# Bounded attention pass: score, bias and exponent tile layouts regrouped by head pair, and the output projection moved within the row loop

A Trainium2 kernel in Tile, reviewed for correctness before it was run.

## The reference

~~~python
import numpy as np
import jax
import jax.numpy as jnp
def _softmax(x, axis=-1):
    return jax.nn.softmax(x, axis=axis)
def _gelu(x):
    return jax.nn.gelu(x, approximate=True)
def _silu(x):
    return jax.nn.silu(x)
def _sigmoid(x):
    return jax.nn.sigmoid(x)
def _layernorm(x, axis=-1, eps=1e-5):
    m = jnp.mean(x, axis=axis, keepdims=True)
    v = jnp.var(x, axis=axis, keepdims=True)
    return (x - m) / jnp.sqrt(v + eps)
def _scatter_add(tgt, idx, src, axis=0):
    return tgt.at[idx].add(src)
def _segment_sum(src, seg, n):
    return jax.ops.segment_sum(src, seg, n)
kernel_name = 'mk_conv_preact_d4_conv_nhwc128_365630'
def setup_inputs(seed: int = 0):
    np.random.seed(seed)
    _w = jnp.asarray
    def _rec_inputs():
        import jax
        import jax.numpy as jnp
        _gk = jax.random.key(seed)
        x = 7.22e-05 + 1 * jax.random.normal(jax.random.fold_in(_gk, 1), (1, 256, 256, 128), jnp.float32)
        return x
    x = _rec_inputs()
    def _L0_conv_setup():
        import jax, jax.numpy as jnp
        import numpy as np
        H = 4
        C = 32
        CZ = 128
        N = 256
        B = 1
        EPS = 1e-05
        key = jax.random.key(seed)
        ks = jax.random.split(key, 8)
        hc = H * C
        return {'z': jax.random.normal(ks[0], (B, N, N, CZ), dtype=jnp.float32), 'ln_scale': jnp.ones((CZ,), dtype=jnp.float32), 'ln_bias': jnp.zeros((CZ,), dtype=jnp.float32), 'Wq': jax.random.normal(ks[1], (CZ, hc), dtype=jnp.float32) * 0.02, 'Wk': jax.random.normal(ks[2], (CZ, hc), dtype=jnp.float32) * 0.02, 'Wv': jax.random.normal(ks[3], (CZ, hc), dtype=jnp.float32) * 0.02, 'Wb': jax.random.normal(ks[4], (CZ, H), dtype=jnp.float32) * 0.02, 'Wg': jax.random.normal(ks[5], (CZ, hc), dtype=jnp.float32) * 0.02, 'Wo': jax.random.normal(ks[6], (hc, CZ), dtype=jnp.float32) * 0.02}
    _L0_conv_all = _L0_conv_setup()
    _L0_conv_in = {k: v for k, v in _L0_conv_all.items() if k in ('ln_scale', 'ln_bias', 'Wq', 'Wk', 'Wv', 'Wb', 'Wg', 'Wo', )}
    del _L0_conv_all
    def _L1_conv_setup():
        import jax, jax.numpy as jnp
        import numpy as np
        B, H, W, C, K, T = (16, 128, 128, 64, 7, 16)
        C2 = 2 * C
        def _pad_and_fft(kr, ki, h, w, k):
            kern = kr + 1j * ki
            ph = (h - k) // 2
            pw = (w - k) // 2
            padded = jnp.pad(kern, ((0, 0), (ph, h - k - ph), (pw, w - k - pw)))
            return jnp.fft.fft2(padded, axes=(-2, -1))
        key = jax.random.key(seed)
        ks = jax.random.split(key, 12)
        d = {'x_ri': jax.random.normal(ks[0], (B, H, W, C2), jnp.float32), 'Wf': jax.random.normal(ks[1], (C2, C2), jnp.float32) * 0.05, 'bf': jnp.zeros((C2,), jnp.float32), 'Wi': jax.random.normal(ks[2], (C2, C2), jnp.float32) * 0.05, 'bi': jnp.zeros((C2,), jnp.float32), 'Wd': jax.random.normal(ks[3], (C2, C2), jnp.float32) * 0.05, 'bd': jnp.zeros((C2,), jnp.float32), 'A_real': jax.random.normal(ks[4], (C, K, K), jnp.float32) * 0.02, 'A_imag': jax.random.normal(ks[5], (C, K, K), jnp.float32) * 0.02, 'B_real': jax.random.normal(ks[6], (C, K, K), jnp.float32) * 0.02, 'B_imag': jax.random.normal(ks[7], (C, K, K), jnp.float32) * 0.02}
        return d
    _L1_conv_all = _L1_conv_setup()
    _L1_conv_in = {k: v for k, v in _L1_conv_all.items() if k in ('Wf', 'bf', 'Wi', 'bi', 'Wd', 'bd', 'A_real', 'A_imag', 'B_real', 'B_imag', )}
    del _L1_conv_all
    def _L2_conv_setup():
        import jax, jax.numpy as jnp
        import numpy as np
        D_PAIR = 128
        D_HIDDEN = 128
        EPS = 1e-05
        def layer_norm(x, w, b):
            mu = jnp.mean(x, axis=-1, keepdims=True)
            var = jnp.var(x, axis=-1, keepdims=True)
            return (x - mu) * jax.lax.rsqrt(var + EPS) * w + b
        key = jax.random.key(seed)
        ks = jax.random.split(key, 8)
        B, N, D, H = (1, 512, D_PAIR, D_HIDDEN)
        pair = jax.random.normal(ks[0], (B, N, N, D), dtype=jnp.float32)
        p_in_w = jax.random.normal(ks[1], (2 * H, D), dtype=jnp.float32) / np.sqrt(D)
        g_in_w = jax.random.normal(ks[2], (2 * H, D), dtype=jnp.float32) / np.sqrt(D)
        p_out_w = jax.random.normal(ks[3], (D, H), dtype=jnp.float32) / np.sqrt(H)
        g_out_w = jax.random.normal(ks[4], (D, D), dtype=jnp.float32) / np.sqrt(D)
        ln_in_w = jnp.ones((D,), jnp.float32)
        ln_in_b = jnp.zeros((D,), jnp.float32)
        ln_out_w = jnp.ones((H,), jnp.float32)
        ln_out_b = jnp.zeros((H,), jnp.float32)
        return {'pair': pair, 'ln_in_w': ln_in_w, 'ln_in_b': ln_in_b, 'p_in_w': p_in_w, 'g_in_w': g_in_w, 'ln_out_w': ln_out_w, 'ln_out_b': ln_out_b, 'p_out_w': p_out_w, 'g_out_w': g_out_w}
    _L2_conv_all = _L2_conv_setup()
    _L2_conv_in = {k: v for k, v in _L2_conv_all.items() if k in ('ln_in_w', 'ln_in_b', 'p_in_w', 'g_in_w', 'ln_out_w', 'ln_out_b', 'p_out_w', 'g_out_w', )}
    del _L2_conv_all
    def _L3_conv_setup():
        import jax, jax.numpy as jnp
        import numpy as np
        KSIZE, CIN, COUT = (3, 128, 128)
        OFF_X, OFF_Y = (1, 1)
        B, H, W_ = (8, 256, 256)
        key = jax.random.key(seed)
        k_in, k_w = jax.random.split(key)
        inputs = jax.random.normal(k_in, (B, H, W_, CIN), dtype=jnp.float32)
        kernel = jnp.zeros((KSIZE, KSIZE, CIN, COUT), dtype=jnp.float32)
        kernel = kernel.at[OFF_X, OFF_Y].set(jnp.ones((CIN, COUT), dtype=jnp.float32))
        bias = jnp.zeros((COUT,), dtype=jnp.float32)
        Wd = jax.random.normal(k_w, (COUT, COUT), dtype=jnp.float32) * (1.0 / np.sqrt(COUT))
        return {'inputs': inputs, 'kernel': kernel, 'bias': bias, 'W': Wd}
    _L3_conv_all = _L3_conv_setup()
    _L3_conv_in = {k: v for k, v in _L3_conv_all.items() if k in ('kernel', 'bias', 'W', )}
    del _L3_conv_all
    return {
        "x": x,
        "L0_conv_ln_scale": _L0_conv_in["ln_scale"],
        "L0_conv_ln_bias": _L0_conv_in["ln_bias"],
        "L0_conv_Wq": _L0_conv_in["Wq"],
        "L0_conv_Wk": _L0_conv_in["Wk"],
        "L0_conv_Wv": _L0_conv_in["Wv"],
        "L0_conv_Wb": _L0_conv_in["Wb"],
        "L0_conv_Wg": _L0_conv_in["Wg"],
        "L0_conv_Wo": _L0_conv_in["Wo"],
        "L1_conv_Wf": _L1_conv_in["Wf"],
        "L1_conv_bf": _L1_conv_in["bf"],
        "L1_conv_Wi": _L1_conv_in["Wi"],
        "L1_conv_bi": _L1_conv_in["bi"],
        "L1_conv_Wd": _L1_conv_in["Wd"],
        "L1_conv_bd": _L1_conv_in["bd"],
        "L1_conv_A_real": _L1_conv_in["A_real"],
        "L1_conv_A_imag": _L1_conv_in["A_imag"],
        "L1_conv_B_real": _L1_conv_in["B_real"],
        "L1_conv_B_imag": _L1_conv_in["B_imag"],
        "L2_conv_ln_in_w": _L2_conv_in["ln_in_w"],
        "L2_conv_ln_in_b": _L2_conv_in["ln_in_b"],
        "L2_conv_p_in_w": _L2_conv_in["p_in_w"],
        "L2_conv_g_in_w": _L2_conv_in["g_in_w"],
        "L2_conv_ln_out_w": _L2_conv_in["ln_out_w"],
        "L2_conv_ln_out_b": _L2_conv_in["ln_out_b"],
        "L2_conv_p_out_w": _L2_conv_in["p_out_w"],
        "L2_conv_g_out_w": _L2_conv_in["g_out_w"],
        "L3_conv_kernel": _L3_conv_in["kernel"],
        "L3_conv_bias": _L3_conv_in["bias"],
        "L3_conv_W": _L3_conv_in["W"],
    }
def reference(x, L0_conv_ln_scale, L0_conv_ln_bias, L0_conv_Wq, L0_conv_Wk, L0_conv_Wv, L0_conv_Wb, L0_conv_Wg, L0_conv_Wo, L1_conv_Wf, L1_conv_bf, L1_conv_Wi, L1_conv_bi, L1_conv_Wd, L1_conv_bd, L1_conv_A_real, L1_conv_A_imag, L1_conv_B_real, L1_conv_B_imag, L2_conv_ln_in_w, L2_conv_ln_in_b, L2_conv_p_in_w, L2_conv_g_in_w, L2_conv_ln_out_w, L2_conv_ln_out_b, L2_conv_p_out_w, L2_conv_g_out_w, L3_conv_kernel, L3_conv_bias, L3_conv_W):
    import jax
    import jax.numpy as jnp
    def _L0_conv_ref(z, ln_scale, ln_bias, Wq, Wk, Wv, Wb, Wg, Wo):
        import jax, jax.numpy as jnp
        import numpy as np
        H = 4
        C = 32
        CZ = 128
        N = 256
        B = 1
        EPS = 1e-05
        b, n = (z.shape[0], z.shape[1])
        mu = jnp.mean(z, axis=-1, keepdims=True)
        var = jnp.mean(jnp.square(z - mu), axis=-1, keepdims=True)
        zn = (z - mu) * jax.lax.rsqrt(var + EPS) * ln_scale + ln_bias
        q = (zn @ Wq).reshape(b, n, n, H, C)
        k = (zn @ Wk).reshape(b, n, n, H, C)
        v = (zn @ Wv).reshape(b, n, n, H, C)
        bias = zn @ Wb
        g = jax.nn.sigmoid(zn @ Wg).reshape(b, n, n, H, C)
        scores = jnp.einsum('bijhd,bikhd->bijkh', q, k) * (1.0 / C ** 0.5)
        scores = scores + bias[:, None, :, :, :]
        a = jax.nn.softmax(scores, axis=-2)
        o = jnp.einsum('bijkh,bikhd->bijhd', a, v)
        o = (g * o).reshape(b, n, n, H * C)
        return o @ Wo
    def _L1_conv_ref(x_ri, Wf, bf, Wi, bi, Wd, bd, A_real, A_imag, B_real, B_imag):
        import jax, jax.numpy as jnp
        import numpy as np
        B, H, W, C, K, T = (16, 128, 128, 64, 7, 16)
        C2 = 2 * C
        def _pad_and_fft(kr, ki, h, w, k):
            kern = kr + 1j * ki
            ph = (h - k) // 2
            pw = (w - k) // 2
            padded = jnp.pad(kern, ((0, 0), (ph, h - k - ph), (pw, w - k - pw)))
            return jnp.fft.fft2(padded, axes=(-2, -1))
        b, h, w, c2 = x_ri.shape
        c = c2 // 2
        k = A_real.shape[-1]
        forget_gate = jax.nn.sigmoid(x_ri @ Wf + bf + 2.0)
        input_gate = jax.nn.sigmoid(x_ri @ Wi + bi)
        delta = jax.nn.softplus(x_ri @ Wd + bd) * 0.1
        A_f = _pad_and_fft(A_real, A_imag, h, w, k)
        B_f = _pad_and_fft(B_real, B_imag, h, w, k)
        A_ri = jnp.concatenate([A_f.real, A_f.imag], 0).transpose(1, 2, 0)[None]
        B_ri = jnp.concatenate([B_f.real, B_f.imag], 0).transpose(1, 2, 0)[None]
        Ar, Ai = (A_ri[..., :c], A_ri[..., c:])
        mag = jnp.sqrt(Ar ** 2 + Ai ** 2 + 1e-08)
        scale = 0.95 * jax.nn.sigmoid(mag) / (mag + 1e-08)
        Ar = Ar * scale
        Ai = Ai * scale
        Br, Bi_ = (B_ri[..., :c], B_ri[..., c:])
        x_r, x_i = (x_ri[..., :c], x_ri[..., c:])
        Bx_r = Br * x_r - Bi_ * x_i
        Bx_i = Br * x_i + Bi_ * x_r
        inp_r = delta[..., :c] * input_gate[..., :c] * Bx_r
        inp_i = delta[..., c:] * input_gate[..., c:] * Bx_i
        fg_r, fg_i = (forget_gate[..., :c], forget_gate[..., c:])
        def step(h_state, _):
            h_r, h_i = h_state
            Ah_r = Ar * h_r - Ai * h_i
            Ah_i = Ar * h_i + Ai * h_r
            return ((fg_r * Ah_r + inp_r, fg_i * Ah_i + inp_i), None)
        h0 = (jnp.zeros_like(x_r), jnp.zeros_like(x_i))
        (h_r, h_i), _ = jax.lax.scan(step, h0, None, length=T)
        return jnp.concatenate([h_r, h_i], axis=-1)
    def _L2_conv_ref(pair, ln_in_w, ln_in_b, p_in_w, g_in_w, ln_out_w, ln_out_b, p_out_w, g_out_w):
        import jax, jax.numpy as jnp
        import numpy as np
        D_PAIR = 128
        D_HIDDEN = 128
        EPS = 1e-05
        def layer_norm(x, w, b):
            mu = jnp.mean(x, axis=-1, keepdims=True)
            var = jnp.var(x, axis=-1, keepdims=True)
            return (x - mu) * jax.lax.rsqrt(var + EPS) * w + b
        H = D_HIDDEN
        L = pair.shape[1]
        pair_norm = layer_norm(pair, ln_in_w, ln_in_b)
        p = jnp.einsum('bijd,hd->bijh', pair_norm, p_in_w)
        g = jax.nn.sigmoid(jnp.einsum('bijd,hd->bijh', pair_norm, g_in_w))
        left = g[..., :H] * p[..., :H]
        right = g[..., H:] * p[..., H:]
        out = jnp.einsum('bikd,bjkd->bijd', left, right / jnp.float32(L))
        out = layer_norm(out, ln_out_w, ln_out_b)
        out = jnp.einsum('bijh,dh->bijd', out, p_out_w)
        gate = jax.nn.sigmoid(jnp.einsum('bijd,ed->bije', pair_norm, g_out_w))
        return gate * out
    def _L3_conv_ref(inputs, kernel, bias, W):
        import jax, jax.numpy as jnp
        import numpy as np
        KSIZE, CIN, COUT = (3, 128, 128)
        OFF_X, OFF_Y = (1, 1)
        B, H, W_ = (8, 256, 256)
        img = jax.lax.conv_general_dilated(inputs, kernel, window_strides=(1, 1), padding='SAME', dimension_numbers=('NHWC', 'HWIO', 'NHWC')) + bias
        return jnp.einsum('bhwc,co->bhwo', img, W)
    def _gn(v, G=32, eps=1e-5):
        B_, H_, W_, C_ = v.shape
        g = v.reshape(B_, H_, W_, G, C_ // G)
        m = jnp.mean(g, axis=(1, 2, 4), keepdims=True)
        s = jnp.var(g, axis=(1, 2, 4), keepdims=True)
        return ((g - m) / jnp.sqrt(s + eps)).reshape(v.shape)
    def _ln_c(v, eps=1e-6):
        m = jnp.mean(v, axis=-1, keepdims=True)
        s = jnp.var(v, axis=-1, keepdims=True)
        return (v - m) / jnp.sqrt(s + eps)
    def _ln_t(v, eps=1e-5):
        m = jnp.mean(v, axis=-1, keepdims=True)
        s = jnp.var(v, axis=-1, keepdims=True)
        return (v - m) / jnp.sqrt(s + eps)
    def _to_tokens(v):
        B_, H_, W_, C_ = v.shape
        return v.reshape(B_, H_ * W_, C_)
    def _from_tokens(t, like):
        return t.reshape(like.shape)
    x = x + _L0_conv_ref(_gn(x), L0_conv_ln_scale, L0_conv_ln_bias, L0_conv_Wq, L0_conv_Wk, L0_conv_Wv, L0_conv_Wb, L0_conv_Wg, L0_conv_Wo)
    x = x + _L1_conv_ref(_gn(x), L1_conv_Wf, L1_conv_bf, L1_conv_Wi, L1_conv_bi, L1_conv_Wd, L1_conv_bd, L1_conv_A_real, L1_conv_A_imag, L1_conv_B_real, L1_conv_B_imag)
    x = x + _L2_conv_ref(_gn(x), L2_conv_ln_in_w, L2_conv_ln_in_b, L2_conv_p_in_w, L2_conv_g_in_w, L2_conv_ln_out_w, L2_conv_ln_out_b, L2_conv_p_out_w, L2_conv_g_out_w)
    x = x + _L3_conv_ref(_gn(x), L3_conv_kernel, L3_conv_bias, L3_conv_W)
    return x
~~~

## The kernel before

This version failed with a data race:

~~~text
PsumBankConflict: PSUM bank conflict (core 0): PE WRITE(sc_3736) and the earlier PE WRITE(sc_3736) both use PSUM bank 2, partitions 0-31, and nothing orders them: the earlier instruction is PE instruction #1071 and engine PE is only synchronized with PE instructions through #1065. PSUM collision: two Tensor Engine matmuls from different row tiles (stationary operands at SBUF partitions 0 and 32, tiling mode 32x128) write the same PSUM bank quadrant (partitions 0-127 and 0-127) without ordering. The PE array runs different row tiles of one tiling mode concurrently; on trn2 this is NRT error 1004 (PSUM_COLLISION) at 4 or more fp32 columns per matmul and silently wrong sums at 1-2 columns. Order the two with a semaphore wait, or put them on different banks. (neuron-cc's scheduler fences such pairs, in a pass concourse does not run; Tile serializes the accesses to each PSUM bank.)
Prior Instruction I-3737 :  PE Matmult out=[dt.float32@sc_3736_set:[[1024, 128], [1, 256]]] in=[dt.float32@tq_3698_set:[[512, 32], [1, 256]], dt.float32@tk_3702_set:[[512, 32], [1, 128]]] start_tensor_calc=True stop_tensor_calc=True tile_size=(32, 128) tile_position=(0, 0) 
Current Instruction I-3738 :  PE Matmult out=[dt.float32@sc_3736_set+256:[[1024, 128], [1, 256]]] in=[dt.float32@tq_3698_set+16384:[[512, 32], [1, 256]], dt.float32@tk_3702_set+16384:[[512, 32], [1, 128]]] start_tensor_calc=True stop_tensor_calc=True tile_size=(32, 128) tile_position=(32, 0) 
~~~

Parts that the change does not touch are left out, as marked.

~~~python
import math
from contextlib import ExitStack
import numpy as np
import concourse.bass as bass
from concourse import mybir
from concourse._compat import with_exitstack
F32 = mybir.dt.float32
AF = mybir.ActivationFunctionType
ALU = mybir.AluOpType
AX = mybir.AxisListType
PSUM = bass.MemoryType.PSUM
DRAM = bass.MemoryType.DRAM
NOSYNC = mybir.DependencyInfo(mybir.DependencyClass.NoSync, mybir.DependencyReason.DATA)
P = 128
N = 256
NPIX = N * N
NCH = NPIX // 512
NH, HD = 4, 32
KS = 7
HC = P // 2
LN_EPS = 1e-5
LN_EXP = "natural_log_exp_and_others"
EXP_TANH = "exp_and_others"
class Kernel:
# ... lines 25 to 28 left out
    def chain(self, key, ins):
        prev = self.last.get(key)
        if prev is not None:
            self.tc.add_manual_dep(ins.ins, prev, NOSYNC, reason=key)
# ... lines 33 to 40 left out
    def column(self, pool, src, name):
        t = pool.tile([src.shape[0], 1], F32, name=name)
        self.nc.sync.dma_start(t, src.rearrange("(c o) -> c o", o=1))
        return t
    def load(self, pool, src, name):
        t = pool.tile(list(src.shape), F32, name=name)
        self.nc.sync.dma_start(t, src)
        return t
    def group_affine(self, pool, psum, stats, group, tag):
        nc = self.nc
        mv = pool.tile([P, 2], F32, name=f"mv{tag}")
        nc.vector.bn_aggr(mv, stats)
        pm = psum.tile([P, 2], F32, name=f"pm{tag}", tag="gn")
        self.mm(pm[:, 0:1], group, mv[:, 0:1])
        mg = pool.tile([P, 1], F32, name=f"mg{tag}")
        nc.vector.tensor_copy(mg, pm[:, 0:1])
        d = pool.tile([P, 1], F32, name=f"gd{tag}")
        nc.vector.tensor_sub(d, mv[:, 0:1], mg)
        v = pool.tile([P, 1], F32, name=f"gv{tag}")
        nc.vector.scalar_tensor_tensor(v, d, d, mv[:, 1:2], ALU.mult, ALU.add)
        pv = psum.tile([P, 2], F32, name=f"pv{tag}", tag="gn")
        self.mm(pv[:, 0:1], group, v)
        sd = pool.tile([P, 1], F32, name=f"sd{tag}")
        self.chain("table", self.act(sd, pv[:, 0:1], AF.Sqrt, bias=self.eps))
        ab = pool.tile([P, 2], F32, name=f"ab{tag}")
# ... lines 66 to 68 left out
    def centering(self, pool, psum, ab, tag):
        lc = pool.tile([P, P], F32, name=f"lc{tag}")
        self.nc.vector.tensor_scalar_mul(lc, self.cmat, ab[:, 0:1])
        pc = psum.tile([P, 2], F32, name=f"pc{tag}", tag="gn")
        self.mm(pc[:, 0:1], self.cmat, ab[:, 1:2])
        cb = pool.tile([P, 1], F32, name=f"cb{tag}")
        self.nc.vector.tensor_copy(cb, pc[:, 0:1])
        return lc, cb
    def layer_norm(self, out, src, lc, cb, work, psum, key):
        nc = self.nc
        n = src.shape[-1]
        zc = psum.tile([P, n], F32, name="zc", tag="zc")
        self.mm(zc, lc, src)
        sq = work.tile([P, n], F32, name="sq", tag="sq")
        self.act(sq, zc, AF.Square, bias=cb)
        var = psum.tile([P, n], F32, name="var", tag="var")
        self.mm(var, self.omat, sq)
        rs = work.tile([P, n], F32, name="rs", tag="rs")
        self.chain(key, self.act(rs, var, AF.Ln, bias=self.eps))
        self.chain(key, self.act(rs, rs, AF.Exp, scale=-0.5))
        nc.vector.scalar_tensor_tensor(out, zc, cb, rs, ALU.add, ALU.mult)
    def constants(self, pool):
        nc = self.nc
# ... lines 92 to 96 left out
        self.eps = pool.tile([P, 1], F32, name="eps")
        nc.vector.memset(self.eps, LN_EPS)
        self.eps8 = pool.tile([P, 1], F32, name="eps8")
        nc.vector.memset(self.eps8, 1e-8)
        self.zero = pool.tile([P, 1], F32, name="zero")
        nc.vector.memset(self.zero, 0.0)
        self.one = pool.tile([P, 1], F32, name="one")
        nc.vector.memset(self.one, 1.0)
    def transpose_in(self, xT, stats):
        nc, tc = self.nc, self.tc
        x = self.i["x"].rearrange("b h w c -> (b h w) c")
        with ExitStack() as c:
            io = c.enter_context(tc.tile_pool(name="p0", bufs=3))
            ps = c.enter_context(tc.tile_pool(name="p0s", bufs=3, space=PSUM))
            for b in range(NPIX // 1024):
                xin = io.tile([P, 8, P], F32, name="xin")
                nc.sync.dma_start(xin, x[b * 1024:(b + 1) * 1024].rearrange("(p t) c -> p t c", t=8))
                xo = io.tile([P, P, 8], F32, name="xo")
                pt = ps.tile([P, 8, P], F32, name="pt")
                for t in range(8):
                    nc.tensor.transpose(pt[:, t, :], xin[:, t, :], self.ident)
                for h in range(2):
                    o, i = xo[:, :, 4 * h:4 * h + 4], pt[:, 4 * h:4 * h + 4, :].rearrange("c t p -> c p t")
                    if h:
                        nc.scalar.copy(o, i)
# ... lines 122 to 127 left out
    def attention(self, xT, x1T, znT, biasD, stats0, stats1):
        nc, tc, I = self.nc, self.tc, self.i
        with ExitStack() as c:
            wp = c.enter_context(tc.tile_pool(name="aw", bufs=1))
            with ExitStack() as c1:
                ps0 = c1.enter_context(tc.tile_pool(name="awp", bufs=2, space=PSUM))
# ... lines 134 to 139 left out
                for nm, f in (("q", -1.0 / math.sqrt(HD)), ("k", 1.0), ("v", 1.0), ("g", 1.0), ("b", -1.0)):
                    raw = raws[nm] = self.load(wp, I["L0_conv_W" + nm], "raw" + nm)
                    m = raw.shape[1]
                    pb = ps0.tile([P, 2], F32, name="pb" + nm, tag="gn")
                    self.mm(pb[:m, 0:1], raw, lnb)
                    wb[nm] = wp.tile([m, 1], F32, name="wb" + nm)
                    nc.vector.tensor_scalar_mul(wb[nm], pb[:m, 0:1], 0.5 if nm == "g" else f)
                    w[nm] = wp.tile([P, m], F32, name="w" + nm)
                    nc.vector.tensor_scalar(w[nm], raw, lns, f, ALU.mult, ALU.mult)
                wb["gn"] = wp.tile([P, 1], F32, name="wbgn")
                nc.vector.tensor_scalar_mul(wb["gn"], wb["g"], -2.0)
                vbl = wp.tile([P, P], F32, name="vbl")
                nc.vector.tensor_copy(vbl, lnb.to_broadcast([P, P]))
                pvb = ps0.tile([P, P], F32, name="pvb")
                self.mm(pvb, vbl, raws["v"])
                vb = wp.tile([P, P], F32, name="vb")
                nc.vector.tensor_copy(vb, pvb)
                wo = {"f": self.load(wp, I["L0_conv_Wo"], "wo"), "h": wp.tile([P, P], F32, name="woh")}
                nc.vector.tensor_scalar_mul(wo["h"], wo["f"], 0.5)
            with ExitStack() as c1:
                io = c1.enter_context(tc.tile_pool(name="a1", bufs=3))
                work = c1.enter_context(tc.tile_pool(name="a1w", bufs=3))
                ps = c1.enter_context(tc.tile_pool(name="a1s", bufs=2, space=PSUM))
                self.table(LN_EXP)
                for b in range(NPIX // 1024):
                    xin = io.tile([P, 1024], F32, name="xin")
                    nc.sync.dma_start(xin, xT[:, b * 1024:(b + 1) * 1024])
                    zn = io.tile([P, 1024], F32, name="zn")
                    bi = io.tile([NH, 1024], F32, name="bi")
                    for h in range(2):
                        s = slice(h * 512, (h + 1) * 512)
                        self.layer_norm(zn[:, s], xin[:, s], lc, cb, work, ps, "table")
                        pb = ps.tile([NH, 512], F32, name="pbias")
                        self.mm(pb, w["b"], zn[:, s])
                        nc.vector.tensor_scalar_add(bi[:, s], pb, wb["b"])
                    nc.gpsimd.dma_start(znT[:, b * 1024:(b + 1) * 1024], zn)
                    nc.gpsimd.dma_start(biasD[:, b * 1024:(b + 1) * 1024], bi)
            flag = self.bounded(wp, raws, w, wb)
            self.last = {}
            with tc.If(flag > 0) as small:
                self.attend_bounded(xT, x1T, znT, biasD, w, wb, vb, wo, stats1)
            self.last = {}
            with small.Else():
                self.attend_any(xT, x1T, znT, biasD, w, wb, wo, stats1)
            self.last = {}
    def bounded(self, wp, raws, w, wb):
        nc, tc = self.nc, self.tc
        V = nc.vector
        with ExitStack() as c:
            sp = c.enter_context(tc.tile_pool(name="bd", bufs=1))
            ps = c.enter_context(tc.tile_pool(name="bdp", bufs=1, space=PSUM))
            m32 = self.load(sp, self.i["c_block32"], "m32")
            wide = sp.tile([P, P], F32, name="wide")
            V.tensor_copy(wide.rearrange("c (h d) -> c h d", h=NH), w["b"].unsqueeze(2).to_broadcast([P, NH, HD]))
            bcol = {}
            sums = sp.tile([P, 8], F32, name="sums")
            junk = sp.tile([P, P], F32, name="junk")
            gram = {}
            for nm, t in (("q", w["q"]), ("k", w["k"]), ("g", w["g"]), ("b", wide)):
                pg = ps.tile([P, P], F32, name="gram" + nm)
                self.mm(pg, t, t)
                gram[nm] = sp.tile([P, P], F32, name="gr" + nm)
                V.tensor_copy(gram[nm], pg)
            V.tensor_tensor(junk, gram["q"], gram["k"], ALU.mult)
            V.tensor_tensor(junk, junk, m32, ALU.mult)
            V.tensor_reduce(sums[:, 0:1], junk, AX.X, ALU.add)
            for n, nm in ((1, "q"), (2, "k"), (5, "g"), (6, "b")):
                j2 = sp.tile([P, P], F32, name="j" + nm)
                V.tensor_tensor(j2, gram[nm], self.ident, ALU.mult)
                V.tensor_reduce(sums[:, n:n + 1], j2, AX.X, ALU.add)
            V.tensor_tensor(sums[:, 3:4], wb["q"], wb["q"], ALU.mult)
            V.tensor_tensor(sums[:, 4:5], wb["k"], wb["k"], ALU.mult)
            pb = ps.tile([P, 2], F32, name="pbw")
            rawb = sp.tile([P, P], F32, name="rawb")
            V.tensor_copy(rawb.rearrange("c (h d) -> c h d", h=NH), raws["b"].unsqueeze(2).to_broadcast([P, NH, HD]))
            self.mm(pb[:, 0:1], rawb, self.lnb)
            cst = sp.tile([P, 2], F32, name="cst")
            V.tensor_copy(cst[:, 0:1], pb[:, 0:1])
            V.tensor_copy(cst[:, 1:2], wb["g"])
            c2 = sp.tile([P, 2], F32, name="c2")
            V.tensor_tensor(c2, cst, cst, ALU.mult)
            ph = ps.tile([P, 5], F32, name="phs")
            self.mm(ph, m32, sums[:, 0:5])
            hs = sp.tile([P, 5], F32, name="hs5")
            V.tensor_copy(hs, ph)
            t = sp.tile([P, 8], F32, name="terms")
            V.tensor_scalar_mul(t[:, 0:1], hs[:, 0:1], float(P * P))
            V.tensor_tensor(t[:, 1:2], hs[:, 1:2], hs[:, 4:5], ALU.mult)
            V.tensor_tensor(t[:, 2:3], hs[:, 2:3], hs[:, 3:4], ALU.mult)
            V.tensor_scalar_mul(t[:, 1:3], t[:, 1:3], float(P))
            V.tensor_tensor(t[:, 3:4], hs[:, 3:4], hs[:, 4:5], ALU.mult)
            V.tensor_scalar_mul(t[:, 4:6], sums[:, 5:7], float(P))
            V.tensor_copy(t[:, 6:8], c2)
            self.chain("table", self.act(t, t, AF.Sqrt))
            tot = sp.tile([P, 1], F32, name="tot")
            V.tensor_reduce(tot, t, AX.X, ALU.add)
            pt = ps.tile([1, P], F32, name="ptot")
            nc.tensor.transpose(pt, tot, self.ident)
            top = sp.tile([1, 2], F32, name="top")
            V.tensor_reduce(top[:, 0:1], pt, AX.X, ALU.max)
            V.tensor_scalar(top[:, 1:2], top[:, 0:1], 30.0, 0.0, ALU.is_lt, ALU.add)
            fl = wp.tile([1, 1], mybir.dt.int32, name="flag")
            V.tensor_copy(fl, top[:, 1:2])
            return nc.values_load(fl[0:1, 0:1])
    def attend_bounded(self, xT, x1T, znT, biasD, w, wb, vb, wo, stats1):
        nc, tc = self.nc, self.tc
        V = nc.vector
        with ExitStack() as c:
            cp = c.enter_context(tc.tile_pool(name="f0", bufs=1))
            tab = nc.scalar.preload_act_table_set(LN_EXP)
            def act(*a, **k):
                ins = self.act(*a, **k)
                tc.add_manual_dep(ins.ins, tab.ins.name, NOSYNC, reason="table")
                return ins
            ones = cp.tile([P, HD], F32, name="ones")
            V.memset(ones, 1.0)
            bT = cp.tile([P, 2, NH, N], F32, name="bT")
            with ExitStack() as c1:
                bp = c1.enter_context(tc.tile_pool(name="f1", bufs=1))
                ps = c1.enter_context(tc.tile_pool(name="f1s", bufs=2, space=PSUM))
                bias = bp.tile([P, 2, NH, N], F32, name="bias")
                for jc in range(2):
                    nc.sync.dma_start(bias[:, jc], biasD.rearrange("h (j k) -> j h k", k=N)[jc * P:(jc + 1) * P])
                for h in range(NH):
                    pt = ps.tile([P, 2, 2, P], F32, name="pbt")
                    for kc in range(2):
                        for jc in range(2):
                            nc.tensor.transpose(pt[:, kc, jc, :], bias[:, jc, h, kc * P:(kc + 1) * P], self.ident)
                    V.tensor_copy(bT[:, :, h], pt.rearrange("p k a j -> p k (a j)"))
            io = c.enter_context(tc.tile_pool(name="f2", bufs=2))
            pj = c.enter_context(tc.tile_pool(name="f3", bufs=3))
            hp = c.enter_context(tc.tile_pool(name="f4", bufs=2))
            ps = c.enter_context(tc.tile_pool(name="f5", bufs=2, space=PSUM))
            loaded, t, e, nd, dn, og, x1s = {}, {}, {}, {}, {}, {}, {}
            def chunk(rp):
                m = rp // 2
                if m not in loaded:
                    cols = slice(m * 1024, m * 1024 + 1024)
                    zn = io.tile([P, 1024], F32, name="zn2")
                    nc.sync.dma_start(zn, znT[:, cols])
                    xr = io.tile([P, 1024], F32, name="xr", bufs=3)
                    nc.sync.dma_start(xr, xT[:, cols])
                    loaded[m] = zn, xr
                s = slice((rp % 2) * 512, (rp % 2) * 512 + 512)
                return tuple(x[:, s] for x in loaded[m])
            def project(rp, nm):
                if rp >= N // 2:
                    return
                z = chunk(rp)[0]
                o = pj.tile([P, 4, P] if nm == "v" else [P, 512], F32, name="t" + nm)
                if nm == "v":
                    pv = ps.tile([P, 4, P], F32, name="ppv", tag="pj")
                    for ch in range(4):
                        self.mm(pv[:, ch, :], z[:, ch * P:(ch + 1) * P], w["v"])
                    V.tensor_tensor(o, pv, vb.unsqueeze(1).to_broadcast([P, 4, P]), ALU.add)
                else:
                    pp = ps.tile([P, 512], F32, name="pp" + nm, tag="pj")
                    self.mm(pp, w[nm], z)
                    if nm == "g":
                        act(o, pp, AF.Exp, bias=wb["gn"], scale=-1.0)
                    else:
                        self.act(o, pp, AF.Identity, bias=wb[nm])
                t[rp, nm] = o
            def score(i):
                if i >= N:
                    return
                q, k, r = t[i // 2, "q"], t[i // 2, "k"], i % 2
                for kc in range(2):
                    sc = ps.tile([P, NH, N], F32, name="sc", tag="sc")
                    for h in range(NH):
                        hs = slice(h * HD, (h + 1) * HD)
                        self.mm(sc[:, h, :], k[hs, r * N + kc * P:r * N + (kc + 1) * P], q[hs, r * N:(r + 1) * N])
                    x = hp.tile([P, NH, N], F32, name="e", bufs=7)
                    V.tensor_tensor(x, sc, bT[:, kc], ALU.add)
                    act(x, x, AF.Exp, scale=-1.0)
                    e[i, kc] = x
            def values(i):
                v, r = t[i // 2, "v"], i % 2
                nd[i] = ps.tile([P, 2, N], F32, name="nd", tag="nd")
                for n in range(2):
                    for kc in range(2):
                        for h in range(NH):
                            hs = slice(h * HD, (h + 1) * HD)
                            lhs = ones if n else v[:, 2 * r + kc, hs]
                            self.mm(nd[i][hs, n, :], lhs, e[i, kc][:, h, :], start=kc == 0, stop=kc == 1)
                d = dn[i] = hp.tile([P, N], F32, name="dn")
                V.scalar_tensor_tensor(d, t[i // 2, "g"][:, r * N:(r + 1) * N], 1.0, nd[i][:, 1, :], ALU.add, ALU.mult)
                act(d, d, AF.Ln)
                act(d, d, AF.Exp, scale=-1.0)
            def divide(i):
                if i < 0:
                    return
                if i % 2 == 0:
                    og[i // 2] = pj.tile([P, 512], F32, name="og")
                rows = slice((i % 2) * N, (i % 2 + 1) * N)
                V.tensor_tensor(og[i // 2][:, rows], nd[i][:, 0, :], dn[i], ALU.mult)
            def output(rp):
                if rp < 0:
                    return
                xr = chunk(rp)[1]
                if rp % 2 == 0:
                    x1s[rp // 2] = io.tile([P, 1024], F32, name="x1")
                x1 = x1s[rp // 2]
                s = slice((rp % 2) * 512, (rp % 2) * 512 + 512)
                px = ps.tile([P, 512], F32, name="px", tag="pj")
                self.mm(px, wo["f"], og[rp])
                V.tensor_tensor(x1[:, s], px, xr, ALU.add)
                V.bn_stats(stats1[:, rp, :], x1[:, s])
                if rp % 2 == 1:
                    nc.gpsimd.dma_start(x1T[:, (rp - 1) * 512:(rp + 1) * 512], x1)
            for rp in range(2):
                for nm in "qkgv":
                    project(rp, nm)
            score(0)
            score(1)
            for i in range(N):
                score(i + 2)
                divide(i - 1)
                for nm in "gv" if i % 2 else "qk":
                    project(i // 2 + 2, nm)
                if i % 2 == 1:
                    output(i // 2 - 1)
                values(i)
            divide(N - 1)
            output(N // 2 - 1)
    def attend_any(self, xT, x1T, znT, biasD, w, wb, wo, stats1):
        nc, tc = self.nc, self.tc
        with ExitStack() as c:
            cp = c.enter_context(tc.tile_pool(name="g0", bufs=1))
            bias = cp.tile([P, 2, NH, N], F32, name="bias")
            for jc in range(2):
                nc.sync.dma_start(bias[:, jc], biasD.rearrange("h (j k) -> j h k", k=N)[jc * P:(jc + 1) * P])
            io = c.enter_context(tc.tile_pool(name="a2", bufs=2))
            pj = c.enter_context(tc.tile_pool(name="a2w", bufs=2))
            hp = c.enter_context(tc.tile_pool(name="a2h", bufs=4))
            ps = c.enter_context(tc.tile_pool(name="a2s", bufs=2, space=PSUM))
            with tc.For_i(0, N // 2) as rp:
                zn = io.tile([P, 512], F32, name="zn2")
                nc.sync.dma_start(zn, znT[:, bass.ds(rp * 512, 512)])
                xr = io.tile([P, 512], F32, name="xr")
                nc.sync.dma_start(xr, xT[:, bass.ds(rp * 512, 512)])
                x1 = io.tile([P, 512], F32, name="x1")
                self.attend(rp, zn, xr, x1, w, wb, wo["h"], bias, pj, hp, ps, stats1)
                nc.sync.dma_start(x1T[:, bass.ds(rp * 512, 512)], x1)
    def attend(self, rp, zn, xr, x1, w, wb, wo, bias, pj, hp, ps, stats1):
        nc = self.nc
        z = zn
        proj = {}
        for nm in ("q", "k", "g"):
            pp = ps.tile([P, 512], F32, name="pp" + nm, tag="pj")
            self.mm(pp, w[nm], z)
            t = pj.tile([P, 512], F32, name="t" + nm)
            if nm == "q":
                self.act(t, pp, AF.Identity, bias=wb["q"])
            elif nm == "k":
                nc.vector.tensor_scalar_add(t, pp, wb["k"])
            else:
                self.act(t, pp, AF.Tanh, bias=wb["g"], scale=0.5)
                nc.vector.tensor_scalar_add(t, t, 1.0)
            proj[nm] = t
        pv = ps.tile([P, 4, P], F32, name="ppv", tag="pj")
        for ch in range(4):
            self.mm(pv[:, ch, :], z[:, ch * P:(ch + 1) * P], w["v"])
        v = pj.tile([P, 4, P], F32, name="tv")
        nc.scalar.copy(v, pv)
        q, k = proj["q"], proj["k"]
        po = ps.tile([P, 2, N], F32, name="po", tag="po", bufs=1)
        for r in range(2):
            for h in range(NH):
                hs = slice(h * HD, (h + 1) * HD)
                sc = ps.tile([P, 2, N], F32, name="sc", tag="sc", bufs=3)
                for jc in range(2):
                    c0 = r * N + jc * P
                    self.mm(sc[:, jc, :], q[hs, c0:c0 + P], k[hs, r * N:(r + 1) * N])
                st = hp.tile([P, 2, N], F32, name="st")
                nc.vector.tensor_tensor(st, sc, bias[:, :, h, :], ALU.add)
                nm = hp.tile([P, 2], F32, name="nm")
                nc.vector.tensor_reduce(nm, st, AX.X, ALU.min)
                su = hp.tile([P, 2], F32, name="su")
                for jc in range(2):
                    self.act(st[:, jc, :], st[:, jc, :], AF.Exp, bias=nm[:, jc:jc + 1], scale=-1.0,
                             accum_out=su[:, jc:jc + 1])
                nc.vector.reciprocal(su, su)
                dg = hp.tile([P, 2, P], F32, name="dg")
                for jc in range(2):
                    nc.vector.tensor_scalar_mul(dg[:, jc, :], self.ident, su[:, jc:jc + 1])
                pe = ps.tile([P, 2, N], F32, name="pe", tag="pe")
                for kc in range(2):
                    for jc in range(2):
                        self.mm(pe[:, kc, jc * P:(jc + 1) * P], st[:, jc, kc * P:(kc + 1) * P], dg[:, jc, :])
                at = hp.tile([P, 2, N], F32, name="at")
                if h % 2:
                    nc.scalar.copy(at, pe)
                else:
                    nc.vector.tensor_copy(at, pe)
                for kc in range(2):
                    self.mm(po[hs, r, :], v[:, 2 * r + kc, hs], at[:, kc, :], start=kc == 0, stop=kc == 1)
        og = pj.tile([P, 512], F32, name="og")
        nc.vector.scalar_tensor_tensor(og, po.rearrange("c r j -> c (r j)"), wb["v"], proj["g"], ALU.add, ALU.mult)
        px = ps.tile([P, 512], F32, name="px", tag="pj")
        self.mm(px, wo, og)
        nc.vector.tensor_tensor(x1, px, xr, ALU.add)
        nc.vector.bn_stats(stats1[:, bass.ds(rp, 1), :].rearrange("p a b -> p (a b)"), x1)
    def spectra(self, HD_, name):
        nc, tc, I = self.nc, self.tc, self.i
        with ExitStack() as c:
            sp = c.enter_context(tc.tile_pool(name=name, bufs=1))
            ps = c.enter_context(tc.tile_pool(name=name + "s", bufs=2, space=PSUM))
            tu = self.load(sp, I["c_rows"], "tu")
            H = sp.tile([46, N, HC], F32, name="H")
            for n, (re, im) in enumerate((("A_real", "A_imag"), ("B_real", "B_imag"))):
                kr, ki = (I["L1_conv_" + x].rearrange("c p q -> p c q") for x in (re, im))
                ka = sp.tile([3 * KS, HC, 2 * KS], F32, name=f"ka{n}")
# ... lines 453 to 456 left out
                for c0 in range(0, HC, 4):
                    ph = ps.tile([P, 4, N], F32, name="ph", tag=f"ph{n}")
# ... lines 459 to 466 left out
    def recurrence(self, x1T, x2T, HD_, stats1, statsR, statsI):
        nc, tc, I = self.nc, self.tc, self.i
        with ExitStack() as c:
            wp = c.enter_context(tc.tile_pool(name="rw", bufs=1))
            ev = wp.tile([46, 2 * N], F32, name="ev")
# ... lines 472 to 474 left out
            with tc.tile_pool(name="rwp", bufs=2, space=PSUM) as ps0:
                ab = self.group_affine(wp, ps0, stats1, self.g4, "1")
                abc = wp.tile([P, 2, 2], F32, name="abc")
# ... lines 478 to 480 left out
                for g, f, add in (("f", 0.5, 2.0), ("i", 0.5, 0.0), ("d", 1.0, 0.0)):
                    raw = self.load(wp, I["L1_conv_W" + g], "rw" + g)
                    bv = I["L1_conv_b" + g].rearrange("(r c) -> c r", c=HC)
                    b0 = wp.tile([P, 2], F32, name="rb" + g)
                    pb = ps0.tile([P, 2], F32, name="rpb" + g, tag="gn")
                    for half in range(2):
                        hs = slice(half * HC, (half + 1) * HC)
                        with nc.allow_non_contiguous_dma("a bias vector"):
                            nc.sync.dma_start(b0[hs, :], bv)
                        for ri in range(2):
                            self.mm(pb[hs, ri:ri + 1], raw[:, ri * HC:(ri + 1) * HC], ab[:, 1:2])
                    gb[g] = wp.tile([P, 2], F32, name="gb" + g)
                    nc.vector.scalar_tensor_tensor(gb[g], b0, add, pb, ALU.add, ALU.add)
                    if f != 1.0:
                        nc.vector.tensor_scalar_mul(gb[g], gb[g], f)
                    gw[g] = wp.tile([P, P], F32, name="gw" + g)
                    nc.vector.tensor_scalar_mul(gw[g], raw, ab[:, 0:1])
            io = c.enter_context(tc.tile_pool(name="r1", bufs=2))
            tp = c.enter_context(tc.tile_pool(name="r1t", bufs=1))
            ps = c.enter_context(tc.tile_pool(name="r1s", bufs=4, space=PSUM))
            for b in range(N // 4):
                self.recur(b, x1T, x2T, HD_, ev, gw, gb, abc, io, tp, ps, statsR, statsI)
    def recur(self, b, x1T, x2T, HD_, ev, gw, gb, abc, io, tp, ps, statsR, statsI):
        nc = self.nc
        V = nc.vector
        wide = lambda n: tp.tile([P, 2, 512], F32, name=n, tag="w", bufs=24)
        thin = lambda n: tp.tile([P, 512], F32, name=n, tag="s", bufs=26)
        both = lambda t: t.unsqueeze(1).to_broadcast([P, 2, 512])
        split = lambda t: t.rearrange("p (r v) -> p r v", v=N)
        MUL, ADD, SUB = ALU.mult, ALU.add, ALU.subtract
# ... lines 511 to 520 left out
        xf = io.tile([P, 1024], F32, name="xf")
        nc.sync.dma_start(xf, x1T[:, b * 1024:(b + 1) * 1024])
        xc = io.tile([P, 2, 512], F32, name="xc")
        hs_ = io.tile([46, 2, 2, HC], F32, name="hs")
# ... lines 525 to 531 left out
        def gate(g):
            z = ps.tile([P, 2, 512], F32, name="z" + g, tag="z")
# ... lines 534 to 538 left out
        def spectrum(n):
            z = ps.tile([P, 2, 2, N], F32, name=f"sp{n}", tag="z")
# ... lines 541 to 572 left out
        A = wide("A")
# ... lines 574 to 631 left out
        x2 = io.tile([P, 2, 512], F32, name="x2")
# ... lines 633 to 638 left out
    def triangle(self, x2T, x3T, leftD, rightD, gateD, prodD, statsR, statsI, stats3):
        nc, tc, I = self.nc, self.tc, self.i
        with ExitStack() as c:
            wp = c.enter_context(tc.tile_pool(name="tw", bufs=1))
            w, wb = {}, {}
            with tc.tile_pool(name="twp", bufs=2, space=PSUM) as ps0:
                abR = self.group_affine(wp, ps0, statsR, self.g8, "2r")
                abI = self.group_affine(wp, ps0, statsI, self.g8, "2i")
                ab = wp.tile([P, 2], F32, name="ab2")
# ... lines 648 to 656 left out
                for nm, m, c0, sc, bb, f in (("pl", "p", 0, lnw, lnb, 1.0), ("pr", "p", P, lnw, lnb, 1.0),
# ... lines 658 to 660 left out
                    pb = ps0.tile([P, 2], F32, name="tpb" + nm, tag="gn")
                    self.mm(pb[:, 0:1], rw, bb)
                    wb[nm] = wp.tile([P, 1], F32, name="twb" + nm)
                    nc.vector.tensor_scalar_mul(wb[nm], pb[:, 0:1], f)
                    w[nm] = wp.tile([P, P], F32, name="tw" + nm)
                    nc.vector.tensor_scalar_mul(w[nm], rw, sc)
            with ExitStack() as c1:
                io = c1.enter_context(tc.tile_pool(name="t1", bufs=2))
                work = c1.enter_context(tc.tile_pool(name="t1w", bufs=3))
                ps = c1.enter_context(tc.tile_pool(name="t1s", bufs=2, space=PSUM))
                for b in range(NPIX // 1024):
                    cols = slice(b * 1024, (b + 1) * 1024)
                    xin = io.tile([P, 1024], F32, name="xin")
                    nc.sync.dma_start(xin, x2T[:, cols])
                    zn = work.tile([P, 1024], F32, name="zn")
                    outs = {nm: io.tile([P, 1024], F32, name="t" + nm) for nm in ("l", "r", "e")}
# ... lines 677 to 681 left out
                    for h in range(2):
                        s = slice(h * 512, (h + 1) * 512)
                        for nm in ("l", "r"):
                            pg = ps.tile([P, 512], F32, name="pg", tag="pg")
                            self.mm(pg, w["g" + nm], zn[:, s])
                            sg = work.tile([P, 512], F32, name="sg")
                            self.chain("table", self.act(sg, pg, AF.Tanh, bias=wb["g" + nm], scale=0.5))
                            nc.vector.tensor_scalar(sg, sg, 0.5, 0.5, ALU.mult, ALU.add)
                            pp = ps.tile([P, 512], F32, name="pp", tag="pp")
                            self.mm(pp, w["p" + nm], zn[:, s])
                            nc.vector.scalar_tensor_tensor(outs[nm][:, s], pp, wb["p" + nm], sg, ALU.add, ALU.mult)
                        pg = ps.tile([P, 512], F32, name="pge", tag="pg")
                        self.mm(pg, w["e"], zn[:, s])
# ... lines 695 to 697 left out
            with ExitStack() as c1:
                io = c1.enter_context(tc.tile_pool(name="t2", bufs=3))
                ps = c1.enter_context(tc.tile_pool(name="t2s", bufs=2, space=PSUM))
                for d in range(P):
                    lr = io.tile([P, 2, 2, N], F32, name="lr")
                    rk = []
                    for n, src in enumerate((leftD, rightD)):
                        nc.sync.dma_start(lr[:, n], src[d].rearrange("(p a k) -> p a k", p=P, a=2))
                        pt = ps.tile([P, 2, 2, P], F32, name=f"pt{n}", tag=f"pt{n}")
                        for a in range(2):
                            for kc in range(2):
                                nc.tensor.transpose(pt[:, kc, a, :], lr[:, n, a, kc * P:(kc + 1) * P], self.ident)
                        t = io.tile([P, 2, 2, P] if n == 0 else [P, 2, P, 2], F32, name=f"k{n}")
                        if n == 0:
                            nc.scalar.copy(t, pt)
                        else:
                            for kc in range(2):
                                nc.vector.tensor_copy(t[:, kc], pt[:, kc].rearrange("k a p -> k p a"))
                        rk.append(t)
                    po = ps.tile([P, 2, N], F32, name="po")
                    for a in range(2):
                        for kc in range(2):
                            self.mm(po[:, a, :], rk[0][:, kc, a, :], rk[1][:, kc].rearrange("k p a -> k (p a)"),
                                    start=kc == 0, stop=kc == 1)
                    o = io.tile([P, 2, N], F32, name="o")
                    self.act(o, po, AF.Copy, scale=1.0 / N)
                    nc.gpsimd.dma_start(prodD[d].rearrange("(p a j) -> p a j", p=P, a=2), o)
            with ExitStack() as c1:
                io = c1.enter_context(tc.tile_pool(name="t3", bufs=3))
                work = c1.enter_context(tc.tile_pool(name="t3w", bufs=3))
                ps = c1.enter_context(tc.tile_pool(name="t3s", bufs=2, space=PSUM))
                self.table(LN_EXP)
                for b in range(NPIX // 1024):
                    cols = slice(b * 1024, (b + 1) * 1024)
                    pr, ga, xin = (io.tile([P, 1024], F32, name=n) for n in ("pr", "ga", "xin"))
# ... lines 733 to 735 left out
                    x3 = io.tile([P, 1024], F32, name="x3")
                    for h in range(2):
                        s = slice(h * 512, (h + 1) * 512)
                        on = work.tile([P, 512], F32, name="on")
                        self.layer_norm(on, pr[:, s], self.cmat, self.zero, work, ps, "table")
                        py = ps.tile([P, 512], F32, name="py")
                        self.mm(py, w["o"], on)
                        y = work.tile([P, 512], F32, name="y")
                        self.act(y, py, AF.Identity, bias=wb["o"], scale=0.5)
                        nc.vector.scalar_tensor_tensor(y, ga[:, s], 1.0, y, ALU.add, ALU.mult)
                        nc.vector.tensor_tensor(x3[:, s], y, xin[:, s], ALU.add)
                        nc.vector.bn_stats(stats3[:, 2 * b + h, :], x3[:, s])
                    nc.gpsimd.dma_start(x3T[:, cols], x3)
    def convolution(self, x3T, stats3):
        nc, tc, I = self.nc, self.tc, self.i
        out = self.out.rearrange("b h w c -> (b h w) c")
        ROWS = 16
        with ExitStack() as c:
            wp = c.enter_context(tc.tile_pool(name="cw", bufs=1))
            kw = wp.tile([P, 9, P], F32, name="kw")
            bw = wp.tile([P, 1], F32, name="bw")
            with tc.tile_pool(name="cwp", bufs=2, space=PSUM) as ps0:
# ... lines 758 to 761 left out
                pb = ps0.tile([P, 2], F32, name="cpb", tag="gn")
                self.mm(pb[:, 0:1], wd, bv)
                nc.vector.tensor_copy(bw, pb[:, 0:1])
                for t in range(9):
                    pk = ps0.tile([P, P], F32, name="cpk")
                    self.mm(pk, kt[:, t, :], wd)
                    nc.vector.tensor_copy(kw[:, t, :], pk)
            io = c.enter_context(tc.tile_pool(name="c1", bufs=2))
            ps = c.enter_context(tc.tile_pool(name="c1s", bufs=2, space=PSUM))
            for blk in range(N // ROWS):
                r0 = blk * ROWS
                lo, hi = max(r0 - 1, 0), min(r0 + ROWS + 1, N)
                xr = io.tile([P, ROWS + 2, N], F32, name="xr")
                xp = io.tile([P, ROWS + 2, N + 2], F32, name="xp")
# ... lines 776 to 783 left out
                for s in range(s0, s1, 6):
                    e = min(s + 6, s1)
                    nc.vector.tensor_scalar(xp[:, s:e, 1:N + 1], xr[:, s:e, :], ab[:, 0:1], ab[:, 1:2], ALU.mult, ALU.add)
                for r in range(0, ROWS, 2):
                    pc = ps.tile([P, 2, N], F32, name="pc")
# ... lines 789 to 791 left out
                    y = io.tile([P, 512], F32, name="y")
                    nc.vector.scalar_tensor_tensor(y, pc.rearrange("c r w -> c (r w)"), bw,
                                                   xr[:, r + 1:r + 3, :].rearrange("c r w -> c (r w)"), ALU.add, ALU.add)
                    pt = ps.tile([P, 4, P], F32, name="pt")
                    yt = y.rearrange("c (p t) -> c t p", t=4)
                    for t in range(4):
                        nc.tensor.transpose(pt[:, t, :], yt[:, t, :], self.ident)
                    o = io.tile([P, 4, P], F32, name="o")
                    nc.scalar.copy(o, pt)
                    p0 = (r0 + r) * N
                    nc.gpsimd.dma_start(out[p0:p0 + 512].rearrange("(p t) c -> p t c", t=4), o)
    def run(self, ctx):
        nc, tc = self.nc, self.tc
        const = ctx.enter_context(tc.tile_pool(name="const", bufs=1))
        dram = ctx.enter_context(tc.tile_pool(name="dram", bufs=1, space=DRAM))
        image = lambda n: dram.tile([P, NPIX], F32, name=n)
        self.constants(const)
        stats = {n: const.tile([P, NCH if n in "013" else NCH // 2, 6], F32, name="stats" + n) for n in ("0", "1", "R", "I", "3")}
        xT, x1T, x2T, x3T, znT = (image(n) for n in ("xT", "x1T", "x2T", "x3T", "znT"))
        biasD = dram.tile([NH, NPIX], F32, name="biasD")
        HD_ = dram.tile([2, 2 * KS, N, HC], F32, name="HD")
# ... lines 813 to 837 left out
_RENAMED = {"L2_conv_p_in_w": "L2_p_in", "L2_conv_g_in_w": "L2_g_in", "L2_conv_p_out_w": "L2_p_out",
# ... lines 839 to 851 left out
def kernel(**inputs):
# ... lines 853 to 857 left out
    aps = {n: nc.dram_tensor(f"in_{n}_dram", a.shape, mybir.dt.from_np(a.dtype), kind="ExternalInput").ap()
           for n, a in arrays.items()}
    out = nc.dram_tensor("out_0_dram", (1, N, N, P), F32, kind="ExternalOutput").ap()
# ... lines 861 to 865 left out
~~~

## The change

The four heads' score matmuls have K=32 and run on four row tiles of the PE array, so each head should own a PSUM bank. Each row's scores are kept in two PSUM tiles, one per head pair, indexed by head, key chunk and query. The transposed bias and the exponentials take the same layout, so one VectorE add and one ScalarE exponential still cover 1024 elements per partition. The output projection of a row pair is issued one iteration sooner, as soon as its second row has been divided.

~~~diff
--- before.py
+++ after.py
@@ -252,9 +252,9 @@
                 tc.add_manual_dep(ins.ins, tab.ins.name, NOSYNC, reason="table")
                 return ins
             ones = cp.tile([P, HD], F32, name="ones")
             V.memset(ones, 1.0)
-            bT = cp.tile([P, 2, NH, N], F32, name="bT")
+            bT = cp.tile([P, NH, 2, N], F32, name="bT")
             with ExitStack() as c1:
                 bp = c1.enter_context(tc.tile_pool(name="f1", bufs=1))
                 ps = c1.enter_context(tc.tile_pool(name="f1s", bufs=2, space=PSUM))
                 bias = bp.tile([P, 2, NH, N], F32, name="bias")
@@ -264,9 +264,9 @@
                     pt = ps.tile([P, 2, 2, P], F32, name="pbt")
                     for kc in range(2):
                         for jc in range(2):
                             nc.tensor.transpose(pt[:, kc, jc, :], bias[:, jc, h, kc * P:(kc + 1) * P], self.ident)
-                    V.tensor_copy(bT[:, :, h], pt.rearrange("p k a j -> p k (a j)"))
+                    V.tensor_copy(bT[:, h].rearrange("p k j -> p (k j)"), pt.rearrange("p k a j -> p (k a j)"))
             io = c.enter_context(tc.tile_pool(name="f2", bufs=2))
             pj = c.enter_context(tc.tile_pool(name="f3", bufs=3))
             hp = c.enter_context(tc.tile_pool(name="f4", bufs=2))
             ps = c.enter_context(tc.tile_pool(name="f5", bufs=2, space=PSUM))
@@ -303,26 +303,28 @@
             def score(i):
                 if i >= N:
                     return
                 q, k, r = t[i // 2, "q"], t[i // 2, "k"], i % 2
+                sc = [ps.tile([P, 2, 2, N], F32, name="sc", tag="sc") for _ in range(2)]
                 for kc in range(2):
-                    sc = ps.tile([P, NH, N], F32, name="sc", tag="sc")
                     for h in range(NH):
                         hs = slice(h * HD, (h + 1) * HD)
-                        self.mm(sc[:, h, :], k[hs, r * N + kc * P:r * N + (kc + 1) * P], q[hs, r * N:(r + 1) * N])
-                    x = hp.tile([P, NH, N], F32, name="e", bufs=7)
-                    V.tensor_tensor(x, sc, bT[:, kc], ALU.add)
+                        self.mm(sc[h // 2][:, h % 2, kc, :], k[hs, r * N + kc * P:r * N + (kc + 1) * P],
+                                q[hs, r * N:(r + 1) * N])
+                for p2 in range(2):
+                    x = hp.tile([P, 2, 2, N], F32, name="e", bufs=7)
+                    V.tensor_tensor(x, sc[p2], bT[:, 2 * p2:2 * p2 + 2], ALU.add)
                     act(x, x, AF.Exp, scale=-1.0)
-                    e[i, kc] = x
+                    e[i, p2] = x
             def values(i):
                 v, r = t[i // 2, "v"], i % 2
                 nd[i] = ps.tile([P, 2, N], F32, name="nd", tag="nd")
                 for n in range(2):
                     for kc in range(2):
                         for h in range(NH):
                             hs = slice(h * HD, (h + 1) * HD)
                             lhs = ones if n else v[:, 2 * r + kc, hs]
-                            self.mm(nd[i][hs, n, :], lhs, e[i, kc][:, h, :], start=kc == 0, stop=kc == 1)
+                            self.mm(nd[i][hs, n, :], lhs, e[i, h // 2][:, h % 2, kc, :], start=kc == 0, stop=kc == 1)
                 d = dn[i] = hp.tile([P, N], F32, name="dn")
                 V.scalar_tensor_tensor(d, t[i // 2, "g"][:, r * N:(r + 1) * N], 1.0, nd[i][:, 1, :], ALU.add, ALU.mult)
                 act(d, d, AF.Ln)
                 act(d, d, AF.Exp, scale=-1.0)
@@ -356,9 +358,9 @@
                 score(i + 2)
                 divide(i - 1)
                 for nm in "gv" if i % 2 else "qk":
                     project(i // 2 + 2, nm)
-                if i % 2 == 1:
+                if i % 2 == 0:
                     output(i // 2 - 1)
                 values(i)
             divide(N - 1)
             output(N // 2 - 1)
~~~

## The check

The check is the build for the chip, then a run in the instruction-level simulator with its race detector on. The run must end, and the outputs must be finite and agree with the reference within bounds. The ways it can end:

A. it passes
B. a data race: two accesses to the same memory (SBUF, PSUM or DRAM) that nothing orders, a PSUM bank conflict among them
C. a semaphore race: a wait that different increments can meet, or an increment or clear that is not ordered with a wait and can change what the wait sees
D. deadlock or hang: instructions wait on each other for ever, whether the build finds the cycle, the simulator stops, or the run times out
E. NaN or inf turns up in an output or on the way
F. wrong values: finite, but they differ from the reference by more than the check allows
G. a read of memory that was never written or still holds another tile's data, or an access out of bounds
H. the build refuses the kernel: no space, an operand or instruction that the hardware rules do not allow, or a check of the builder such as low-precision accumulation
I. the chip stops the program with an error

## The review, before the run

**PSUM banks of the scores (the earlier failure).** The old `[P, NH, N]` tile put two heads of 256 fp32 in each 2 KiB bank, so row tiles 0 and 32 met in one bank.
- The new write target is `sc[h // 2][:, h % 2, kc, :]`. In a `[P, 2, 2, N]` tile the stride of `h % 2` is 512 fp32, exactly one bank. The slot is bank-aligned and two banks long.
- Heads 0 to 3 therefore have four separate banks. The only two matmuls in a bank are kc=0 and kc=1 of one head, both on row tile 32h.
- The Trainium skill's PSUM page says a collision of two PE writes needs different row tiles in one bank and quadrant. That pairing is gone.
- The kc=1 matmul opens a new group in the bank and clears its bits. The kc=0 group is already complete, and its data stays.

**Reuse of score slots.** Tag `sc` has two slots, and each row takes both.
- The next row's first write waits for the VectorE add `V.tensor_tensor(x, sc[p2], ...)`, which itself waited for all four matmuls of that tile.
- If a pair-0 tile lands in the slot a pair-1 tile held, the row tile changes from 64 to 0. The PE → VectorE → PE chain still orders the two.

**Other PE writes.**
- `nd[i][hs, n, :]` has K=128 and M=32, so heads differ in column tile and quadrant, never in row tile. For each n, kc=1 closes every group before n=1 starts.
- The `pj` matmuls use the full array.
- In `attend`, each `sc` bank belongs to one head.

**PSUM space.** sc takes 2×2 banks, nd 2×1 and pj 2×1, eight in all, as before.

**Layout.**
- `pt` is [k, kc, jc, j]. Flattened as `(k a j)` it fills `bT[:, h]` as [kc, 256 queries].
- `bT[:, 2 * p2:2 * p2 + 2]` selects heads 2·p2 and 2·p2+1 in the same head, kc, j order as `sc[p2]`.
- `values` reads `e[i, h // 2][:, h % 2, kc, :]` against `v[:, 2 * r + kc, hs]`. Head, chunk and key rows agree, and every part of each tile is written before it is read.
- The negated q and bias with `scale=-1.0` still give exp(score).
- The three operands of the add are contiguous and of equal shape, and only one is in PSUM.

**SBUF slots.**
- `e` is still 4 KiB, two per row. Rows i, i+1 and i+2 hold six of seven slots.
- `bT` is unchanged at 8 KiB.
- `dn` and `nd` need two live tiles at most.

**Moved output.**
- At i=2m, `divide(i - 1)` is row 2m-1, which completes `og[m-1]` before `output(m-1)` reads it.
- i=0 calls output(-1), which returns. i=254 gives output 126, and the tail gives 127, so each index runs once.
- The `xr` chunk m is last read at i=4m+4, where chunk m+2 is loaded just before. Three chunks are live and there are three buffers.
- `og` lives a shorter time than before.

**Deadlock.** The px matmul for m-1 needs `values(2m-1)`, which needs only scores and projections issued earlier. The pj slots held by q and k of m+2 drain into tq and tk slots whose old tiles were last read in `score(2m-1)`, issued at i=2m-3. No cycle was found. Opening both sc slots at once is safe, since each is freed by an add that needs only an `e` slot.

**Least trust.** Two places remain. The two-slot `sc` ring is now filled by two tiles open together. The phases after attention were not reached by the failing run, and parts of them are not shown. The visible shapes in `spectrum` suggest one PSUM tile per n, and the triangle and convolution matmuls shown have K=128.

Chances: A 0.86, B 0.06, C 0.005, D 0.02, E 0.005, F 0.025, G 0.01, H 0.01, I 0.005.

Forecast: A

## The result

The version passed the check.

## Why

The earlier run decides the main point. It names two matmuls into one `sc` tile: stationary operands at partitions 0 and 32, outputs at element 0 and `+256`, both in bank 2. Those are heads 0 and 1 of the old `[P, NH, N]` tile, where 256 fp32 per head put two heads in each 2 KiB bank. The report says PE was synchronized only through #1065, so its closing remark that Tile serializes accesses to each bank did not cover this PE pair.

**Score banks.** The new target is `sc[h // 2][:, h % 2, kc, :]`. In `[P, 2, 2, N]` the `h % 2` step is 2×256 = 512 fp32, one whole bank. The two writers of a bank are now kc=0 and kc=1 of one head, both on row tile 32h. The small slip would be the order `[:, kc, h % 2, :]`: the tile would keep its shape and size, but each bank would again hold heads 0 and 1, or 2 and 3, and the same conflict would return.

**Reuse of the two slots.** A new row takes both `sc` slots. Each is freed by `V.tensor_tensor(x, sc[p2], bT[:, 2 * p2:2 * p2 + 2], ALU.add)`, which needs the matmuls of that tile to be done. So a change of row tile between tenants of a slot goes through VectorE.

**Two groups in one bank.** kc=0 is complete in one matmul before kc=1 starts. The clearing of bits by kc=1 therefore costs nothing. Had the kc=0 group been a sum still open when kc=1 started, its next matmul would have overwritten the partial sum.

**Layout agreement.** `bT[:, h]` receives `pt` flattened as `(k a j)`, which gives kc and then 256 queries. The scores and `e[i, h // 2][:, h % 2, kc, :]` use the same head, kc, query order. Because both middle dims of the `e` tile are 2, a swap of the two middle indices in that read alone would keep every shape legal and give wrong values.

**Moved output.** At i=2m, `divide(i - 1)` fills the second half of `og[m-1]`, and `output(m-1)` comes after it in the same trip. Had `output` been put before `divide`, `og` would have been read half-written. Indices 0 to 126 run in the loop and 127 in the tail. The `xr` chunk c is last read at i=4c+4, just after chunk c+2 is loaded, so three chunks are live at once, which is what `bufs=3` holds. The next load, of chunk c+3, comes at i=4c+8.

**Space.** The banks still total 4 + 2 + 2 = 8, and `e` uses six of seven slots across rows i to i+2.

Some things are not settled. No run has the layout change without the moved output. The move cannot account for the old conflict, since the two matmuls named both come from `score`. The failing run was in the bounded branch. If the passing run took it too, `attend_any` was built but not run. The pass says that the phases after attention met the check, but the lines left out give no account of why.

## On a chip

The Trainium skill's PSUM page says that different row tiles of one tiling mode in one bank and quadrant raise a collision at four or more columns and give silently wrong sums at one or two; by the code's index arithmetic that pairing is gone from the scores. A run on a chip is not shown, so real overlap in time remains open, and the branch not taken remains open too.

## The review in hindsight

The forecast was right. The step that decided it was "the stride of `h % 2` is 512 fp32, exactly one bank", followed by a list of each bank's remaining writers and their row tiles. That answers the earlier report in its own terms instead of trusting that two tiles must be better than one.

It also worked out the moved `output` by trip numbers, including the chunk count against `bufs=3`.

One gap is real. The review's line on `attend`, "each `sc` bank belongs to one head", agrees with the code, but it does not say whether the run would reach that path. The failing report, with its 1024-wide `sc` tile, shows the bounded branch being taken, and the flag in `bounded` is computed from weights. The review did not say that a pass might leave `attend_any` unexercised.

## What to carry to other kernels

When matmuls with K=32 run on different row tiles, compute the bank of every output from its stride in bytes, and list the row tiles that write each bank. Two row tiles of one tiling mode in one bank quadrant need an ordering or a separate bank or quadrant; program order on PE did not satisfy the race detector here. When a layout is regrouped to fix this, check every producer and consumer of that index order, because equal dimension sizes hide a swap.
